# A change to a kernel

A Trainium2 kernel in Tile. Each change is traced through the code before it is run; then its result is given, and at the end why.

## The inputs

From the reference program:

~~~python
kernel_name = 'mk_prb_d1_jaxref_r2_d10c29'
_drawn_inputs = setup_inputs
def setup_inputs(seed: int=0):
    np.random.seed(seed)
    _w = jnp.asarray
    def _L0_attn_setup():
        import jax, jax.numpy as jnp
        import numpy as np
        B, S, D, H = (4, 1024, 512, 16)
        HD = D // H
        key = jax.random.key(seed)
        ks = jax.random.split(key, 5)
        s = 1.0 / np.sqrt(D)
        return {'x': jax.random.normal(ks[0], (B, S, D), dtype=jnp.float32), 'W_attn': jax.random.normal(ks[1], (D, 3 * D), dtype=jnp.float32) * s, 'b_attn': jnp.zeros((3 * D,), dtype=jnp.float32), 'W_proj': jax.random.normal(ks[2], (D, D), dtype=jnp.float32) * s, 'b_proj': jnp.zeros((D,), dtype=jnp.float32)}
    _L0_attn_in = _L0_attn_setup()
    def _L0_ffn_setup():
        import jax, jax.numpy as jnp
        import numpy as np
        BLOCK = 16
        _GRID = jnp.array([0.0, 0.5, 1.0, 1.5, 2.0, 3.0, 4.0, 6.0], dtype=jnp.float32)
        _MID = jnp.array([0.25, 0.75, 1.25, 1.75, 2.5, 3.5, 5.0], dtype=jnp.float32)
        def fp4_quant_dequant(x):
            shape = x.shape
            xb = x.reshape(shape[:-1] + (shape[-1] // BLOCK, BLOCK))
            scale = jnp.max(jnp.abs(xb), axis=-1, keepdims=True) / 6.0
            scale = jnp.maximum(scale, jnp.float32(1e-12))
            xn = xb / scale
            idx = jnp.searchsorted(_MID, jnp.abs(xn))
            q = _GRID[idx] * jnp.sign(xn) * scale
            return q.reshape(shape)
        def fp4_linear(x, w):
            xq = fp4_quant_dequant(x)
            wq = fp4_quant_dequant(w)
            return jnp.einsum('bsk,nk->bsn', xq, wq)
        key = jax.random.key(seed)
        k1, k2, k3, k4 = jax.random.split(key, 4)
        H, I = (512, 1408)
        x = jax.random.normal(k1, (4, 2048, H), dtype=jnp.float32)
        w_gate = jax.random.normal(k2, (I, H), dtype=jnp.float32) * 0.02
        w_up = jax.random.normal(k3, (I, H), dtype=jnp.float32) * 0.02
        w_down = jax.random.normal(k4, (H, I), dtype=jnp.float32) * 0.02
        return {'x': x, 'w_gate': w_gate, 'w_up': w_up, 'w_down': w_down}
    _L0_ffn_in = _L0_ffn_setup()
    _d = {'L0_attn_x': _L0_attn_in['x'], 'L0_attn_W_attn': _L0_attn_in['W_attn'], 'L0_attn_b_attn': _L0_attn_in['b_attn'], 'L0_attn_W_proj': _L0_attn_in['W_proj'], 'L0_attn_b_proj': _L0_attn_in['b_proj'], 'L0_ffn_w_gate': _L0_ffn_in['w_gate'], 'L0_ffn_w_up': _L0_ffn_in['w_up'], 'L0_ffn_w_down': _L0_ffn_in['w_down']}
    _x0 = _d['L0_attn_x']
    _d['L0_attn_x'] = jax.random.normal(jax.random.fold_in(jax.random.key(seed), 1), (8, 1024, 512), dtype=_x0.dtype)
    del _x0
    return _d
def setup_inputs(seed=0):
    import zlib
    import numpy as np
    out = dict(_drawn_inputs(seed))
    spreads = {'L0_attn_b_attn': (0.0, 0.1), 'L0_attn_b_proj': (0.0, 0.1)}
    factors = {}
    for name, (base, spread) in spreads.items():
        noise = np.random.default_rng([zlib.crc32(name.encode()), seed]).standard_normal(out[name].shape)
        drawn = base * np.exp(spread * noise) if base else spread * noise
        out[name] = jnp.asarray(drawn.astype(out[name].dtype))
    for name, factor in factors.items():
        out[name] = (out[name] * factor).astype(out[name].dtype)
    return out
~~~

## The kernel

This version passes the check below. Parts that the changes do not touch are left out, as marked.

~~~python
import itertools
from contextlib import ExitStack
import concourse.bass as bass
import concourse.tile as tile
from concourse import mybir
from concourse.masks import make_causal_mask, make_identity
from concourse._compat import with_exitstack
F32 = mybir.dt.float32
F32R = mybir.dt.float32r
BF16 = mybir.dt.bfloat16
I32 = mybir.dt.int32
AF = mybir.ActivationFunctionType
ALU = mybir.AluOpType
AX = mybir.AxisListType
PSUM = bass.MemoryType.PSUM
DRAM = bass.MemoryType.DRAM
P = 128
HEADS = 16
BLOCK = 16
# ... lines 20 to 34 left out
):
    nc = tc.nc
    B, S, D = x.shape
    I = w_gate.shape[0]
    HD = D // HEADS
    NC = D // P
    NI = I // P
    NT = S // P
    QT = 2
    QW = QT * P
    HPC = P // HD
    HU = 2
    NU = HEADS // HU
    assert NU == NT
    QG = 4
# ... lines 50 to 55 stand in the diff
    const = ctx.enter_context(tc.tile_pool(name="const", bufs=1))
    p1 = ctx.enter_context(tc.tile_pool(name="p1", bufs=1))
    p2 = ctx.enter_context(tc.tile_pool(name="p2", bufs=2))
    p3 = ctx.enter_context(tc.tile_pool(name="p3", bufs=3))
    p4 = ctx.enter_context(tc.tile_pool(name="p4", bufs=4))
# ... lines 61 to 67 stand in the diff
    mask = const.tile([P, P], F32, name="mask")
    make_causal_mask(nc, mask, mask_val=MASKED)
    power = const.tile([P, 1], F32, name="power")
    nc.gpsimd.memset(power, -0.5)
    pick_f = p1.tile([P, HPC, P], F32, name="full")
# ... lines 73 to 79 left out
    zeros = p1.tile([P, W], F32, name="high")
# ... lines 81 to 87 left out
    bv = const.tile([P, NC], F32, name="bv")
    bp = const.tile([P, D], F32, name="bp")
    wgT = const.tile([P, NC, I], F32, name="wgT")
    wuT = const.tile([P, NC, I], F32, name="wuT")
    wdT = const.tile([P, NI, D], F32, name="wdT")
# ... lines 93 to 99 stand in the diff
            waiting_list.append(self)
        def now(self):
            if self.action is not None:
# ... lines 103 to 112 stand in the diff
            self.cols = itertools.cycle(range(0, src.shape[2], 2 * P))
            self.loaded = []
        def load(self):
            if self.count is not None:
                self.count -= 1
                if self.count < 0:
                    return
            col = next(self.cols)
            w = self.pool.tile([P, NC, 2 * P], F32, name=self.name)
            nc.sync.dma_start(out=w, in_=self.src[:, :, col : col + 2 * P])
            self.loaded.append(w)
        def take(self):
            return self.loaded.pop(0)
    ring_a = Ring(p2, "wa", wa_in, B * NT // QT * 3 * D // (2 * P))
    ring_p = Ring(p1, "wp", wp_in)
    def load_biases():
        nc.sync.dma_start(out=bv, in_=b_attn[2 * D : 3 * D].rearrange("(c p) -> p c", p=P))
        nc.sync.dma_start(out=bp, in_=b_proj.partition_broadcast(P))
        wide = p1.tile([P, NC, P], F32, name="xqT")
# ... lines 132 to 169 stand in the diff
            rows, cols = src.shape
            for r in range(0, rows, P):
                for c in range(0, cols, CW):
                    pieces.append((src, dst, r, c, min(CW, cols - c)))
        def load(src, dst, r, c, w):
            raw = p3.tile([P, CW], F32, name="hid")[:, :w]
            nc.sync.dma_start(out=raw, in_=src[r : r + P, c : c + w])
# ... lines 177 to 193 stand in the diff
    def normed(tl):
        xt = tl.xt
        stats = p4.tile([P, 6], F32, name="stats")
        mv = p4.tile([P, 2], F32, name="mv")
        rstd = p4.tile([P, 1], F32, name="rstd")
        nc.vector.bn_stats(stats, xt)
# ... lines 200 to 249 stand in the diff
                            pq[:, j, :],
                            lhsT=wa[:, c, j * P : (j + 1) * P],
                            rhs=xnT[:, c, :],
                            start=(c == 0),
                            stop=(c == NC - 1),
# ... lines 255 to 257 left out
                full = p1.tile([P, 2, QW], F32, name="full")
                for j in range(2):
                    nc.scalar.activation(
                        full[:, j, :],
                        pq[:, j, :],
                        AF.Identity,
# ... lines 264 to 284 stand in the diff
                        pv[:, i, :],
                        lhsT=xnT[:, c, i * P : (i + 1) * P],
                        rhs=wa[:, c, :],
                        start=(c == 0),
                        stop=(c == NC - 1),
                    )
            ring_a.load()
# ... lines 292 to 303 stand in the diff
            tl = p5.tile([P, HU, W], F32R, name=name)
            for g, piece in enumerate(pieces):
                nc.sync.dma_start(
                    out=tl.bitcast(F32)[g * HD : (g + 1) * HD],
                    in_=un.batch.qk[s, piece, f, r0 * HD : (r0 + HU) * HD, h * W : (h + 1) * W].rearrange(
# ... lines 309 to 314 left out
            v = p4.tile([P, QG, HU * HD], F32, name="vs")
# ... lines 316 to 320 left out
    def maxima(un):
        NK = QG * HU
        neg = p2.tile([P, 3, NK], F32, name="neg")
        for t in range(NT):
            Q, i = t // QG, t % QG
            for r in range(HU):
# ... lines 327 to 333 stand in the diff
                        rhs=un.ks[h][:, r, :n],
                        start=True,
                        stop=True,
# ... lines 337 to 344 stand in the diff
        by_head = lambda a: a.rearrange("p (i r) -> p r i", r=HU)
        nc.vector.tensor_copy(high, neg[:, :2, :])
# ... lines 347 to 359 stand in the diff
            Later(2.5, load)
        def load():
            un.shT = shifts[un.n % 2]
            for q in range(2):
# ... lines 364 to 372 stand in the diff
            waiting = []
            sums = [p1.tile([P, W], F32, name=f"sum{r}") for r in range(HU)]
            def summed(group):
                for r in range(HU):
# ... lines 377 to 387 stand in the diff
                    nc.tensor.matmul(
                        y[row : row + HD, q0:],
                        lhsT=un.vs[h][:, jj, r * HD : (r + 1) * HD],
                        rhs=pr[:, q0:],
                        start=(j < 2),
                        stop=(j >= last - 1),
# ... lines 394 to 407 stand in the diff
                    nc.tensor.matmul(
                        w[:, q0:],
                        lhsT=un.ks[h][:, r, jj * P : (jj + 1) * P],
                        rhs=un.qs[Q][:, r, q0:],
                        start=False,
                        stop=True,
# ... lines 414 to 419 stand in the diff
                            in_=pr[:, q0 : q0 + P],
                            compare_op=ALU.is_ge,
                            fill=0.0,
                            base=0,
# ... lines 424 to 442 stand in the diff
                    nc.tensor.matmul(
                        z[row : row + HD, :],
                        lhsT=ones,
                        rhs=sums[r][:, half * W // 2 : (half + 1) * W // 2],
                        start=True,
                        stop=True,
# ... lines 449 to 459 stand in the diff
                    nc.sync.dma_start(
                        out=un.batch.y[part, f, rows, Q * W : (Q + 1) * W],
                        in_=yu[part * HU * HD : (part + 1) * HU * HD, :],
                    )
                for g in range(2 * HU):
# ... lines 465 to 525 stand in the diff
                    Later(4.0, lambda following=following: load(following))
                for i0, w in chunks:
                    yield Job(tl, i0, w)
        stream = jobs()
        older = []
        while True:
            pair = [job for job in (next(stream, None), next(stream, None)) if job is not None]
            if not pair and not older:
# ... lines 534 to 546 stand in the diff
                if not pair:
# ... lines 548 to 554 stand in the diff
    def finish(tl):
        t = tl.t
        def load_part():
            tl.stored.now()
            part = p3.tile([P, D], F32, name="res")
            nc.sync.dma_start(out=part, in_=tl.part)
            return part
        cols = slice(t * P, (t + 1) * P)
        parts = []
        for part in range(2):
            yT = p1.tile([P, NC, P], F32, name=f"yT{part}")
            nc.sync.dma_start(out=yT, in_=tl.batch.y[part, :, :, cols].rearrange("f p t -> p f t"))
            parts.append(yT)
        yT, more = parts
        inv = p1.tile([P, NC, P], F32, name="inv_y")
        heads = tl.batch.inverses.rearrange("(f u) q r t -> q u r f t", u=HPC // HU)
        for r in range(HPC):
            nc.sync.dma_start(
# ... lines 573 to 584 stand in the diff
                nc.tensor.matmul(po, lhsT=yT[:, c, :], rhs=wp[:, c, :], start=(c == 0), stop=(c == NC - 1))
# ... lines 586 to 595 stand in the diff
            self.v = dram.tile([NT, P, D], F32, name="v_kept")
            self.y = dram.tile([2, NC, P, S], F32, name="y_kept")
            self.sums = dram.tile([NU, 2, 2 * HU, W // 2], F32, name="sums_kept")
            self.inverses = dram.tile([NU, 2, HU, W], F32, name="inv_kept")
    class Job:
        def __init__(self, tl, i0, w):
            self.tl, self.i0, self.w = tl, i0, w
# ... lines 603 to 637 stand in the diff
    def begin(n):
        tl = tiles[n]
        if tl.t == 0:
            batches.append(Batch())
# ... lines 642 to 648 stand in the diff
        nc.sync.dma_start(out=bqk, in_=b_attn[0 : 2 * D].rearrange("(s c p) -> p s c", p=P, c=NC))
# ... lines 650 to 658 stand in the diff
        for un in units:
            un.batch = None
        for n in range(3):
            units[n].batch = batches[0]
        ring_p.load()
        for n, h in ((0, 0), (0, 1), (1, 0)):
# ... lines 665 to 675 stand in the diff
            if n == N - AHEAD + 1:
                for half in range(2):
                    wp = p2.tile([P, NC, 2 * P], F32, name="wa")
                    nc.sync.dma_start(out=wp, in_=wp_in[:, :, half * 2 * P : (half + 1) * 2 * P])
                    resident.append(wp)
            streams = []
# ... lines 682 to 685 left out
            def loads(n=n):
                if n + 1 < N:
                    load_half(units[n + 1], 1)
                if n + 2 < N:
                    load_half(units[n + 2], 0)
                if n + 1 < N:
# ... lines 692 to 701 stand in the diff
                part = (PIECES - EARLY) / LAG * 0.5
                streams.append((up_to(weights_steps, part, late), part))
# ... lines 704 to 718 stand in the diff
_INS = [
# ... lines 720 to 729 left out
def kernel(**inputs):
# ... lines 731 to 737 left out
    for name in _INS:
        a = _np.ascontiguousarray(inputs[name])
        arrays[f"in_{name}_dram"] = a
        args.append(nc.dram_tensor(f"in_{name}_dram", a.shape, _mybir.dt.from_np(a.dtype), kind="ExternalInput").ap())
    for i, (shape, dtype) in enumerate(_OUTS):
        dt = _mybir.dt.from_np(_np.dtype(dtype))
        args.append(nc.dram_tensor(f"out_{i}_dram", shape, dt, kind="ExternalOutput").ap())
# ... lines 745 to 749 left out
~~~

## The check

Each version is built for the chip and then run in the instruction-level simulator with its race detector on. The run must end, and the outputs must be finite and agree with the reference within bounds. A version can fail by a data race, a semaphore race, a deadlock, NaN or inf, wrong values, a read of memory that it has not written, or a refusal by the build. The simulator fills memory that was never written with NaN and refuses most reads of bytes that still belong to an earlier tile. Tile gives a tile its slot at its first write; tiles of one tag take their slots in the order in which the code first writes them, while other ready work may be reordered; a deadlock over slots is found when the kernel is built.

## Change 1, to the kernel above

~~~diff
--- before.py
+++ after.py
@@ -50,6 +50,10 @@
     W = QG * P
     AHEAD = 10
     LAG = 8
+    SPREAD = 1.4
+    HOP = 0.15
+    TABLE = 1.3
+    AHEAD_OF_OTHERS = 0.3
     SCALE = HD**-0.5
     CW = 4 * P
     chunks = [(c, min(CW, I - c)) for c in range(0, I, CW)]
@@ -61,7 +65,7 @@
     p5 = ctx.enter_context(tc.tile_pool(name="p5", bufs=5))
     p8 = ctx.enter_context(tc.tile_pool(name="p8", bufs=8))
     dram = ctx.enter_context(tc.tile_pool(name="dram", bufs=4, space=DRAM))
-    ps_g = ctx.enter_context(tc.tile_pool(name="ps_g", bufs=6, space=PSUM))
+    ps_g = ctx.enter_context(tc.tile_pool(name="ps_g", bufs=1, space=PSUM))
     ps_a = ctx.enter_context(tc.tile_pool(name="ps_a", bufs=1, space=PSUM))
     ident = const.tile([P, P], F32, name="ident")
     make_identity(nc, ident)
@@ -93,7 +97,22 @@
     wa_in = w_attn.rearrange("(c p) f -> p c f", p=P)
     wp_in = w_proj.rearrange("(c p) f -> p c f", p=P)
     clock = [0.0]
+    free = {"act": 0.0, "dve": 0.0, "pool": 0.0}
+    table = [None]
     waiting_list = []
+    def on(engine, us, after=0.0):
+        free[engine] = max(free[engine], clock[0], after + HOP) + us
+        return free[engine]
+    def act(columns, after=0.0, function="other"):
+        if function == "other":
+            function = table[0]
+        switch = TABLE if function != table[0] else 0.0
+        table[0] = function
+        return on("act", 0.1 + 0.00095 * columns + switch, after)
+    def dve(us, after=0.0):
+        return on("dve", us, after)
+    def pool(us, after=0.0):
+        return on("pool", us, after)
     class Later:
         def __init__(self, us, action):
             self.due, self.action = clock[0] + us, action
@@ -103,10 +122,29 @@
                 action, self.action = self.action, None
                 action()
     def passed(us):
-        clock[0] += us
-        for entry in [e for e in waiting_list if e.due <= clock[0]]:
-            waiting_list.remove(entry)
-            entry.now()
+        end = clock[0] + us
+        while True:
+            due = [e for e in waiting_list if e.due <= end]
+            if not due:
+                break
+            first = min(due, key=lambda e: e.due)
+            waiting_list.remove(first)
+            clock[0] = max(clock[0], first.due)
+            first.now()
+        clock[0] = end
+    class Banks:
+        def __init__(self):
+            self.tiles = [ps_g.tile([P, W], F32, name=f"bank{k}") for k in range(6)]
+            self.at = [0.0] * 6
+        def when(self, count):
+            return sorted(self.at)[count - 1] if count else 0.0
+        def take(self):
+            k = self.at.index(min(self.at))
+            self.at[k] = float("inf")
+            return k, self.tiles[k]
+        def back(self, k, time):
+            self.at[k] = time
+    banks = Banks()
     class Ring:
         def __init__(self, pool, name, src, count=None):
             self.pool, self.name, self.src, self.count = pool, name, src, count
@@ -132,38 +170,81 @@
         nc.vector.tensor_copy(wide, bv.unsqueeze(2).broadcast_to([P, NC, P]))
         for half in range(2):
             wp = ring_p.take()
-            pb = ps_g.tile([P, 2 * P], F32, name="g")
+            k, bank = banks.take()
+            pb = bank[:, : 2 * P]
             for c in range(NC):
                 nc.tensor.matmul(pb, lhsT=wide[:, c, :], rhs=wp[:, c, :], start=(c == 0), stop=(c == NC - 1))
             cols = slice(half * 2 * P, (half + 1) * 2 * P)
             nc.vector.tensor_tensor(bp[:, cols], pb, bp[:, cols], ALU.add)
             ring_p.load()
-    def quantised(src, w, xs, spreader=None):
-        nb = w // BLOCK
-        blocks = lambda a: a.rearrange("p (n e) -> p n e", e=BLOCK)
-        spread = lambda a: a.unsqueeze(2).broadcast_to([P, nb, BLOCK])
-        scale = p4.tile([P, CW // BLOCK], F32, name="scale")[:, :nb]
-        inv = p4.tile([P, CW // BLOCK], F32, name="inv")[:, :nb]
-        nc.vector.tensor_reduce(scale, blocks(src), AX.X, ALU.max, apply_absolute_value=True)
-        nc.vector.tensor_scalar(scale, scale, 1.0 / 6.0, 1e-12, ALU.mult, ALU.max)
-        nc.vector.reciprocal(inv, scale)
-        nc.vector.tensor_scalar_mul(inv, inv, 1.0 - 2.0**-24)
-        step = p1.tile([P, CW], F32, name="step")[:, :w]
-        spreader = spreader or nc.vector
-        spreader.tensor_tensor(blocks(xs), blocks(src), spread(inv), ALU.mult)
-        nc.vector.tensor_scalar(
-            step.bitcast(I32), xs.bitcast(I32), 0x7F800000, None, ALU.bitwise_and
-        )
-        nc.vector.tensor_scalar(step, step, 1.0, 1.5 * 2.0**22, ALU.max, ALU.mult)
-        nc.vector.tensor_tensor(xs, xs, step, ALU.add)
-        nc.vector.tensor_tensor(xs, xs, step, ALU.subtract)
-        spreader.tensor_tensor(blocks(xs), blocks(xs), spread(scale), ALU.mult)
-        return xs
-    def transposed(dst, src, n, engine):
-        pt = ps_g.tile([P, 512], F32, name="g")
+            passed(1.8)
+            banks.back(k, dve(0.4))
+    running = []
+    class Quantised:
+        def __init__(self, src, w, xs, after=0.0, helper=False):
+            while len(running) > 1:
+                running[0].done()
+            running.append(self)
+            self.out, self.end = xs, 0.0
+            self.left = []
+            start = max(0.0, after - clock[0])
+            for wide, us, engine, action in self.operations(src, w, xs, helper):
+                us = us + wide * w / CW
+                self.left.append(Later(start, lambda us=us, engine=engine, action=action: self.one(us, engine, action)))
+                start += SPREAD * us
+            self.expected = clock[0] + start
+        def one(self, us, engine, action):
+            action()
+            self.end = on(engine, us, self.end)
+        def ready(self):
+            return self.expected if any(e.action for e in self.left) else self.end
+        def done(self):
+            for entry in self.left:
+                entry.now()
+            if self in running:
+                running.remove(self)
+            return self.out
+        def operations(self, src, w, xs, helper):
+            nb = w // BLOCK
+            blocks = lambda a: a.rearrange("p (n e) -> p n e", e=BLOCK)
+            spread = lambda a: a.unsqueeze(2).broadcast_to([P, nb, BLOCK])
+            scale = p4.tile([P, CW // BLOCK], F32, name="scale")[:, :nb]
+            inv = p4.tile([P, CW // BLOCK], F32, name="inv")[:, :nb]
+            step = p2.tile([P, CW], F32, name="step")[:, :w]
+            spreader, name, cost = (nc.gpsimd, "pool", 1.1) if helper else (nc.vector, "dve", 0.68)
+            def scales():
+                nc.vector.tensor_scalar(scale, scale, 1.0 / 6.0, 1e-12, ALU.mult, ALU.max)
+                nc.vector.reciprocal(inv, scale)
+                nc.vector.tensor_scalar_mul(inv, inv, 1.0 - 2.0**-24)
+            def powers():
+                nc.vector.tensor_scalar(
+                    step.bitcast(I32), xs.bitcast(I32), 0x7F800000, None, ALU.bitwise_and
+                )
+                nc.vector.tensor_scalar(step, step, 1.0, 1.5 * 2.0**22, ALU.max, ALU.mult)
+            return [
+                (
+                    0.65,
+                    0.0,
+                    "dve",
+                    lambda: nc.vector.tensor_reduce(
+                        scale, blocks(src), AX.X, ALU.max, apply_absolute_value=True
+                    ),
+                ),
+                (0.15, 0.55, "dve", scales),
+                (cost, 0.0, name, lambda: spreader.tensor_tensor(blocks(xs), blocks(src), spread(inv), ALU.mult)),
+                (0.9, 0.0, "dve", powers),
+                (0.67, 0.0, "dve", lambda: nc.vector.tensor_tensor(xs, xs, step, ALU.add)),
+                (0.67, 0.0, "dve", lambda: nc.vector.tensor_tensor(xs, xs, step, ALU.subtract)),
+                (cost, 0.0, name, lambda: spreader.tensor_tensor(blocks(xs), blocks(xs), spread(scale), ALU.mult)),
+            ]
+    def transposed(dst, src, n):
+        k, bank = banks.take()
         for i in range(n):
-            nc.tensor.transpose(pt[:, i * P : (i + 1) * P], src[:, i * P : (i + 1) * P], ident)
-        engine(dst, pt[:, : n * P].rearrange("p (n e) -> p n e", e=P))
+            nc.tensor.transpose(bank[:, i * P : (i + 1) * P], src[:, i * P : (i + 1) * P], ident)
+        nc.scalar.copy(dst, bank[:, : n * P].rearrange("p (n e) -> p n e", e=P))
+        end = act(n * P, clock[0] + 0.11 * n)
+        banks.back(k, end)
+        return end
     def weights_quantised():
         pieces = []
         for src, dst in ((w_gate, wgT), (w_up, wuT), (w_down, wdT)):
@@ -177,17 +258,17 @@
             return raw
         loaded = [load(*piece) for piece in pieces[:2]]
         done = []
+        yield 0.0, clock[0] + 4.0, 0
         for k, piece in enumerate(pieces):
             if k + 2 < len(pieces):
                 loaded.append(load(*pieces[k + 2]))
             raw = loaded.pop(0)
-            done.append((piece, quantised(raw, piece[4], raw, nc.gpsimd)))
-            yield 0.0
-            if k > 0 or k == len(pieces) - 1:
-                for (_, dst, r, c, w), wq in done[: 2 if k == len(pieces) - 1 else 1]:
-                    transposed(dst[:, c // P : (c + w) // P, r : r + P], wq, w // P, nc.scalar.copy)
-                done.pop(0)
-            yield 0.5
+            done.append((piece, Quantised(raw, piece[4], raw, helper=k < EARLY)))
+            while len(done) > (1 if k + 1 < len(pieces) else 0):
+                (_, dst, r, c, w), wq = done.pop(0)
+                yield 0.0, wq.ready(), 1
+                transposed(dst[:, c // P : (c + w) // P, r : r + P], wq.done(), w // P)
+                yield 0.11 * w / P, 0.0, 0, 0.5
     def load_tokens(tl):
         tl.xt = p2.tile([P, D], F32, name="xt")
         nc.sync.dma_start(out=tl.xt, in_=x[tl.b, tl.t * P : (tl.t + 1) * P, :])
@@ -200,50 +281,55 @@
         nc.vector.bn_aggr(mv, stats)
         nc.vector.tensor_scalar_add(rstd, mv[:, 1:2], EPS)
         nc.gpsimd.tensor_tensor(rstd, rstd, power, ALU.pow)
+        yield 0.0, pool(0.6, dve(1.05)), 0
         nc.vector.tensor_scalar(xt, xt, mv[:, 0:1], rstd, ALU.subtract, ALU.mult)
+        tl.ready = dve(0.6)
         if tl.n >= NT:
-            tl.xs = quantised(xt, D, p1.tile([P, CW], F32, name="xs"))
+            tl.xs = Quantised(xt, D, p1.tile([P, CW], F32, name="xs"))
     def prepare(tl):
         i = tl.t % QT
         if i == 0:
             tl.batch.xnT = p1.tile([P, NC, QW], F32, name="xnT")
-        transposed(tl.batch.xnT[:, :, i * P : (i + 1) * P], tl.xt, NC, nc.scalar.copy)
-        yield 0.5
+        yield 0.0, tl.ready, 1
+        end = transposed(tl.batch.xnT[:, :, i * P : (i + 1) * P], tl.xt, NC)
+        yield 0.45, 0.0, 0
         if tl.n >= NT:
             yield from keep_quantised(tl, tl.xs)
         if tl.n + 2 < N:
             load_tokens(tiles[tl.n + 2])
         if tl.n + 1 < N:
-            normed(tiles[tl.n + 1])
+            yield from normed(tiles[tl.n + 1])
         if i == QT - 1:
-            yield from project(tl.batch, tl.t // QT)
+            yield from project(tl.batch, tl.t // QT, end)
     def prepare_late(tl):
         xt = p3.tile([P, D], F32, name="res")
         nc.sync.dma_start(out=xt, in_=x[tl.b, tl.t * P : (tl.t + 1) * P, :])
         tl.xt = xt
-        yield 0.5
-        normed(tl)
-        xq = quantised(tl.xt, D, tl.xt)
-        yield 2.0
+        yield 0.0, clock[0] + 4.0, 0
+        yield from normed(tl)
+        xq = Quantised(tl.xt, D, tl.xt, tl.ready)
         yield from keep_quantised(tl, xq)
     kept = []
     stored = []
     def settle(entries):
         while entries:
-            entries.pop().now()
+            entries.pop(0).now()
     def keep_quantised(tl, xq):
+        yield 0.0, xq.ready(), 1
         settle(kept)
         xqT = p1.tile([P, NC, P], F32, name="xqT")
-        transposed(xqT, xq, NC, nc.scalar.copy)
+        end = transposed(xqT, xq.done(), NC)
         tl.xq = dram.tile([P, NC, P], F32, name="xq_kept", bufs=AHEAD + LAG + 4)
-        kept.append(Later(2.0, lambda: nc.sync.dma_start(out=tl.xq, in_=xqT)))
-        yield 0.5
-    def project(batch, g):
+        kept.append(Later(end - clock[0] + 0.5, lambda: nc.sync.dma_start(out=tl.xq, in_=xqT)))
+        yield 0.45, 0.0, 0
+    def project(batch, g, after):
         xnT = batch.xnT
+        yield 0.0, after, 1
         for s in range(2):
             for f in range(0, NC, 2):
                 wa = ring_a.take()
-                pq = ps_g.tile([P, 2, QW], F32, name="g")
+                k, bank = banks.take()
+                pq = bank.rearrange("p (j t) -> p j t", j=2)
                 for j in range(2):
                     for c in range(NC):
                         nc.tensor.matmul(
@@ -264,21 +350,27 @@
                         bias=bqk[:, s, f + j : f + j + 1],
                         scale=SCALE if s == 0 else 1.0,
                     )
+                    end = act(QW, clock[0] + 1.7 * (j + 1))
+                banks.back(k, end)
                 high = p1.tile([P, 2, QW], F32R, name="high")
                 low = full.bitcast(F32R)
-                nc.vector.tensor_copy(high, full)
-                nc.vector.tensor_tensor(low, full, high.bitcast(F32), ALU.subtract)
+                def split(full=full, high=high, low=low):
+                    nc.vector.tensor_copy(high, full)
+                    nc.vector.tensor_tensor(low, full, high.bitcast(F32), ALU.subtract)
+                    dve(1.1)
                 def store(s=s, f=f, high=high, low=low):
                     for piece, part in ((0, high), (1, low)):
                         nc.sync.dma_start(
                             out=batch.qk[s, piece, f : f + 2, :, g * QW : (g + 1) * QW].rearrange("f p t -> p f t"),
                             in_=part.bitcast(F32),
                         )
-                stored.append(Later(4.0, store))
-                yield 3.4
+                stored.append(Later(end - clock[0] - 0.3, split))
+                stored.append(Later(end - clock[0] + 2.0, store))
+                yield 3.44, 0.0, 1
         for f in range(0, NC, 2):
             wa = ring_a.take()
-            pv = ps_g.tile([P, QT, 2 * P], F32, name="g")
+            k, bank = banks.take()
+            pv = bank.rearrange("p (i t) -> p i t", i=QT)
             for i in range(QT):
                 for c in range(NC):
                     nc.tensor.matmul(
@@ -292,12 +384,14 @@
             settle(stored)
             v_out = p1.tile([P, QT, 2 * P], F32, name="full")
             nc.scalar.copy(v_out, pv)
+            end = act(W, clock[0] + 3.44)
+            banks.back(k, end)
             def store(f=f, v_out=v_out):
                 nc.sync.dma_start(
                     out=batch.v[g * QT : (g + 1) * QT, :, f * P : (f + 2) * P].rearrange("t p e -> p t e"), in_=v_out
                 )
-            stored.append(Later(3.0, store))
-            yield 3.4
+            stored.append(Later(end - clock[0] + 0.5, store))
+            yield 3.44, 0.0, 1
     def load_half(un, h):
         f, r0 = un.u * HU // HPC, un.u * HU % HPC
         for name, s, pieces, lst in (("qs", 0, (0, 0, 1, 1), un.qs), ("ks", 1, (0, 1, 0, 1), un.ks)):
@@ -327,7 +421,9 @@
                 k = i * HU + r
                 for h in range(Q + 1):
                     n = W if h < Q else (i + 1) * P
-                    sc = ps_g.tile([P, W], F32, name="g")
+                    bank, sc = banks.take()
+                    cost = max(0.11, n * 0.000444)
+                    end = clock[0] + cost
                     nc.tensor.matmul(
                         sc[:, :n],
                         lhsT=un.qs[Q][:, r, i * P : (i + 1) * P],
@@ -337,8 +433,11 @@
                     )
                     if h == Q:
                         nc.vector.tensor_tensor(sc[:, n - P : n], sc[:, n - P : n], mask, ALU.add)
+                        end = dve(0.3, end)
                     nc.vector.tensor_reduce(neg[:, Q + h, k : k + 1], sc[:, :n], AX.X, ALU.max, negate=True)
-                    yield n * 0.00044
+                    end = dve(0.08 + 0.00105 * n, end)
+                    banks.back(bank, end)
+                    yield cost, 0.0, 1
         nc.vector.tensor_tensor(neg[:, 1, :], neg[:, 1, :], neg[:, 2, :], ALU.min)
         high = p2.tile([P, 2, NK], F32R, name="neg_high")
         stat = p2.tile([P, 2, 2, HU, QG], F32, name="stat")
@@ -347,13 +446,14 @@
         for q in range(2):
             nc.vector.tensor_copy(stat[:, 0, q], by_head(high.bitcast(F32)[:, q, :]))
             nc.vector.tensor_tensor(stat[:, 1, q], by_head(neg[:, q, :]), stat[:, 0, q], ALU.subtract)
-        yield 0.6
         rows = 2 * 2 * NK
-        pt = ps_g.tile([P, W], F32, name="g")
+        yield 0.0, dve(1.1), 1, 0.3
+        bank, pt = banks.take()
         nc.tensor.transpose(pt[:rows, :P], stat.rearrange("p e q r i -> p (e q r i)"), ident)
         statT = p2.tile([rows, P], F32, name="statT")
         nc.scalar.copy(statT, pt[:rows, :P])
-        yield 0.3
+        end = act(P, clock[0] + 0.15)
+        banks.back(bank, end)
         def store():
             un.shift = dram.tile([2, 2, HU, W], F32, name="shift_kept")
             nc.sync.dma_start(out=un.shift.rearrange("e q r (i p) -> (e q r i) p", p=P), in_=statT)
@@ -364,9 +464,13 @@
                 for r in range(HU):
                     row = (q * HU + r) * HD
                     nc.sync.dma_start(out=un.shT.bitcast(F32)[row : row + 2, :], in_=un.shift[:, q, r, :])
-        Later(2.0, store)
+            un.ready = clock[0] + 4.0
+        Later(end - clock[0] + 0.5, store)
+        yield 0.15, 0.0, 0, 0.3
     def weigh(un):
         f, r0 = un.u * HU // HPC, un.u * HU % HPC
+        emptied = 0.0
+        yield 0.0, un.ready, 2
         for Q in range(2):
             y = ps_a.tile([P, W], F32, name="y")
             last = (Q + 1) * QG - 1
@@ -377,11 +481,12 @@
                     prs = [(pr, q0) for _, s, pr, q0 in group if s == r]
                     if group[0][0] == 0:
                         nc.gpsimd.tensor_tensor(sums[r], prs[0][0], prs[1][0], ALU.add)
+                        pool(1.35)
                     else:
                         for pr, q0 in prs:
+                            pool(0.1 + (W - q0) * 0.0024)
                             nc.gpsimd.tensor_tensor(sums[r][:, q0:], sums[r][:, q0:], pr[:, q0:], ALU.add)
             def weighted():
-                spent = 0.35
                 for j, r, pr, q0 in waiting:
                     h, jj = j // QG, j % QG
                     row = (j % 2 * HU + r) * HD
@@ -394,14 +499,14 @@
                         skip_group_check=True,
                         tile_position=(0, row),
                     )
-                    spent += (W - q0) * 0.00044
-                return spent
+                return 0.3 + (W - min(q0 for _, _, _, q0 in waiting)) * 0.0017
+            ready = 0.0
             for j in range(last + 1):
                 h, jj = j // QG, j % QG
                 q0 = jj * P if h == Q else 0
                 fresh = []
                 for r in range(HU):
-                    w = ps_g.tile([P, W], F32, name="g")
+                    bank, w = banks.take()
                     nc.tensor.matmul(
                         w[:, q0:], lhsT=pick[:, Q * HU + r, :], rhs=un.shT[:, q0:], start=True, stop=False
                     )
@@ -414,6 +519,9 @@
                     )
                     pr = p8.tile([P, W], F32, name="pr")
                     nc.scalar.activation(pr[:, q0:], w[:, q0:], AF.Exp)
+                    cost = max(0.22, (W - q0) * 0.00089)
+                    end = act(W - q0, clock[0] + cost * (r + 1), "exp")
+                    banks.back(bank, end)
                     if h == Q:
                         nc.gpsimd.affine_select(
                             out=pr[:, q0 : q0 + P],
@@ -424,19 +532,26 @@
                             pattern=[[1, P]],
                             channel_multiplier=-1,
                         )
+                        end = pool(0.37, end)
                     if j == 1 and q0 > 0:
                         nc.gpsimd.memset(pr[:, :q0], 0.0)
+                        end = pool(0.2)
                     fresh.append((j, r, pr, 0 if j < 2 else q0))
-                yield (W - q0) * 0.00044 * 4
                 if j % 2 == 0 and waiting:
-                    yield weighted()
+                    yield 2 * cost, max(ready, emptied), 0
+                    yield weighted(), 0.0, 2
                     waiting = []
+                else:
+                    yield 2 * cost, 0.0, 2 if j < last else 0
                 waiting += fresh
+                ready = end
                 if j % 2 == 1:
                     summed(waiting)
-            yield 0.8
-            spent = weighted()
-            z = ps_g.tile([P, W // 2], F32, name="g")
+            added = free["pool"]
+            yield 0.0, max(ready, emptied), 0
+            yield weighted(), added, 1
+            bank, full_z = banks.take()
+            z = full_z[:, : W // 2]
             for r in range(HU):
                 for half in range(2):
                     row = (r * 2 + half) * HD
@@ -449,11 +564,13 @@
                         skip_group_check=True,
                         tile_position=(0, row),
                     )
-            yield spent + 0.45
-            yu = p2.tile([P, W], F32, name="yu")
+            yu = p1.tile([P, W], F32, name="yu")
             nc.scalar.copy(yu, y)
+            emptied = act(W)
             zs = p2.tile([P, W // 2], F32, name="zs")
             nc.scalar.copy(zs, z)
+            end = act(W // 2, clock[0] + 0.65)
+            banks.back(bank, end)
             def store(Q=Q, yu=yu, zs=zs):
                 rows = slice(r0 * HD, (r0 + HU) * HD)
                 for part in range(2):
@@ -465,61 +582,77 @@
                     nc.sync.dma_start(out=un.batch.sums[un.u, Q, g : g + 1, :], in_=zs[g * HD : g * HD + 1, :])
                 if Q == 1:
                     Later(8.0, invert)
-            Later(4.0, store)
-            yield 0.0
+            Later(end - clock[0] + 0.5, store)
+            yield 0.65, 0.0, 2
         def invert():
             flat = HU * S // P
             z = p2.tile([P, flat], F32, name="z")
             nc.sync.dma_start(out=z, in_=un.batch.sums[un.u].rearrange("q g (p e) -> (q g p) e", e=flat))
-            nc.vector.reciprocal(z, z)
             inverses = un.batch.inverses[un.u].rearrange("q r (p e) -> (q r p) e", e=flat)
-            Later(12.0, lambda: nc.sync.dma_start(out=inverses, in_=z))
+            Later(5.0, lambda: nc.vector.reciprocal(z, z))
+            Later(8.0, lambda: nc.sync.dma_start(out=inverses, in_=z))
     def load(tl):
         tl.xqT = p3.tile([P, NC, P], F32, name="xqT_in")
         nc.sync.dma_start(out=tl.xqT, in_=tl.xq)
+        tl.there = clock[0] + 4.0
     def network(tiles):
+        emptied = [0.0]
         def turn(job):
+            yield 0.0, job.hq.ready(), 1
             job.hqT = p2.tile([P, CW // P, P], F32, name="hqT")
-            transposed(job.hqT[:, : job.w // P, :], job.hq, job.w // P, nc.scalar.copy)
-            yield 0.5
+            job.turned = transposed(job.hqT[:, : job.w // P, :], job.hq.done(), job.w // P)
+            yield 0.11 * job.w / P, 0.0, 0
         def down(job):
             tl = job.tl
+            yield 0.0, max(job.turned, emptied[0] if job.i0 == 0 else 0.0), 0
             if job.i0 == 0:
                 tl.acc = ps_a.tile([P, D], F32, name="acc")
                 tl.xr = p3.tile([P, D], F32, name="res")
                 nc.sync.dma_start(out=tl.xr, in_=x[tl.b, tl.t * P : (tl.t + 1) * P, :])
-                nc.gpsimd.tensor_tensor(tl.xr, tl.xr, bp, ALU.add)
+                def with_bias():
+                    nc.gpsimd.tensor_tensor(tl.xr, tl.xr, bp, ALU.add)
+                    pool(1.35)
+                tl.biased = Later(6.0, with_bias)
             for j in range(job.w // P):
                 i = job.i0 // P + j
                 nc.tensor.matmul(
                     tl.acc, lhsT=job.hqT[:, j, :], rhs=wdT[:, i, :], start=(i == 0), stop=(i == NI - 1)
                 )
+                if i == NI - 1:
+                    xr = tl.xr
+                    tl.biased.now()
+                    nc.vector.tensor_tensor(xr, tl.acc, xr, ALU.add)
+                    emptied[0] = dve(0.7, clock[0] + 0.86)
+                    tl.part = dram.tile([P, D], F32, name="part_kept", bufs=NT + 8)
+                    tl.stored = Later(
+                        emptied[0] - clock[0] + 1.0, lambda: nc.sync.dma_start(out=tl.part, in_=xr)
+                    )
                 if j % 2 == 1 or j == job.w // P - 1:
-                    yield 0.86 * (j % 2 + 1)
-            if i == NI - 1:
-                xr = tl.xr
-                nc.vector.tensor_tensor(xr, tl.acc, xr, ALU.add)
-                tl.part = dram.tile([P, D], F32, name="part_kept", bufs=NT + 8)
-                tl.stored = Later(8.0, lambda: nc.sync.dma_start(out=tl.part, in_=xr))
-            yield 0.1
+                    yield 0.86 * (j % 2 + 1), 0.0, 0
         def product(job, wT):
-            job.g = ps_g.tile([P, CW], F32, name="g")
+            yield 0.0, job.tl.there, 1
+            job.bank, g = banks.take()
+            job.g = g[:, : job.w]
             for c in range(NC):
                 nc.tensor.matmul(
-                    job.g[:, : job.w],
+                    job.g,
                     lhsT=job.tl.xqT[:, c, :],
                     rhs=wT[:, c, job.i0 : job.i0 + job.w],
                     start=(c == 0),
                     stop=(c == NC - 1),
                 )
-                if c % 2 == 1:
-                    yield 1.7 * job.w / CW
+                if c == 1:
+                    yield 1.72 * job.w / CW, 0.0, 0
         def gated(job):
             job.hid = p3.tile([P, CW], F32, name="hid")[:, : job.w]
-            nc.scalar.activation(job.hid, job.g[:, : job.w], AF.Silu)
+            nc.scalar.activation(job.hid, job.g, AF.Silu)
+            job.gated = act(job.w, clock[0] + 1.72 * job.w / CW, "silu")
+            banks.back(job.bank, job.gated)
         def hidden(job):
-            nc.vector.tensor_tensor(job.hid, job.hid, job.g[:, : job.w], ALU.mult)
-            job.hq = quantised(job.hid, job.w, job.hid)
+            nc.vector.tensor_tensor(job.hid, job.hid, job.g, ALU.mult)
+            end = dve(0.65, max(job.gated, clock[0] + 1.72 * job.w / CW))
+            banks.back(job.bank, end)
+            job.hq = Quantised(job.hid, job.w, job.hid, end)
         def jobs():
             for tl, following in zip(tiles, tiles[1:] + [None]):
                 if following is not None:
@@ -534,13 +667,16 @@
                 return
             for job in pair:
                 yield from product(job, wgT)
-            for job in pair:
-                gated(job)
+                if job is pair[-1]:
+                    for each in pair:
+                        gated(each)
+                yield 1.72 * job.w / CW, 0.0, 0
             if older:
                 yield from down(older[0])
             for k, job in enumerate(pair):
                 yield from product(job, wuT)
                 hidden(job)
+                yield 1.72 * job.w / CW, 0.0, 0
                 if k == 0 and older[1:]:
                     yield from turn(older[1])
             if older[1:]:
@@ -548,7 +684,6 @@
                     yield from turn(older[1])
                 yield from down(older[1])
             if pair:
-                yield 0.5
                 yield from turn(pair[0])
             older = pair
     resident = []
@@ -573,12 +708,14 @@
                 out=inv[r * HD : (r + 1) * HD],
                 in_=heads[t // QG, r // HU, r % HU, :, t % QG * P : (t % QG + 1) * P].partition_broadcast(HD),
             )
+        part = load_part() if tl.part is not None else None
+        yield 0.0, clock[0] + 6.0, 0, 1.0
         nc.vector.tensor_tensor(yT, yT, more, ALU.add)
         nc.vector.tensor_tensor(yT, yT, inv, ALU.mult)
-        yield 3.0
-        part = load_part() if tl.part is not None else None
+        yield 0.0, dve(1.4), 1, 1.0
         for half in range(2):
-            po = ps_g.tile([P, 2 * P], F32, name="g")
+            k, bank = banks.take()
+            po = bank[:, : 2 * P]
             cols = slice(half * 2 * P, (half + 1) * 2 * P)
             wp = resident[half] if resident else ring_p.take()
             for c in range(NC):
@@ -586,10 +723,15 @@
             if not resident:
                 ring_p.load()
             if part is None:
+                while tl.stored is None:
+                    yield 0.0, clock[0] + 1.0, 0
                 part = load_part()
+                yield 0.0, clock[0] + 4.0, 0
             nc.vector.tensor_tensor(part[:, cols], po, part[:, cols], ALU.add)
-            yield 1.7
-        Later(6.0, lambda: nc.sync.dma_start(out=out[tl.b, t * P : (t + 1) * P, :], in_=part))
+            end = dve(0.42, clock[0] + 1.72)
+            banks.back(k, end)
+            yield 1.72, 0.0 if resident else clock[0] + 6.0, 1
+        Later(end - clock[0] + 0.5, lambda: nc.sync.dma_start(out=out[tl.b, t * P : (t + 1) * P, :], in_=part))
     class Batch:
         def __init__(self):
             self.qk = dram.tile([2, 2, NC, P, S], F32, name="qk_kept")
@@ -603,35 +745,62 @@
     class Tile:
         def __init__(self, n):
             self.n, self.b, self.t = n, n // NT, n % NT
-            self.part = None
+            self.part, self.stored, self.ready, self.there = None, None, 0.0, 0.0
     class Unit:
         def __init__(self, n):
             self.n, self.b, self.u = n, n // NU, n % NU
-            self.qs, self.ks, self.vs, self.shT = [], [], [], None
-    def run(step):
-        for cost in step:
+            self.qs, self.ks, self.vs, self.shT, self.ready = [], [], [], None, 0.0
+    def merge(streams):
+        live = [Stream(total, steps) for total, steps in ((t, s) for s, t in streams)]
+        while live:
+            least = min(s.share() for s in live)
+            start = lambda s: max(s.ready, banks.when(s.banks))
+            near = [s for s in live if s.share() - least < AHEAD_OF_OTHERS] or live
+            now = [s for s in near if start(s) <= clock[0] + 0.05]
+            if now:
+                s = min(now, key=Stream.share)
+            else:
+                s = min(near, key=start)
+                if start(s) == float("inf"):
+                    s = min(live, key=start)
+                if start(s) > clock[0]:
+                    passed(start(s) - clock[0])
+            if not s.step():
+                live.remove(s)
+    class Stream:
+        def __init__(self, total, steps):
+            self.total, self.steps = total, steps
+            self.done, self.ready, self.banks = 0.0, 0.0, 0
+        def share(self):
+            return self.done / self.total
+        def step(self):
+            said = next(self.steps, None)
+            if said is None:
+                return False
+            cost, self.ready, self.banks = said[:3]
+            self.done += said[-1] if len(said) > 3 else cost
             passed(cost)
-    def merge(streams):
-        live = [[0.0, total, step] for step, total in streams]
-        while live:
-            s = min(live, key=lambda s: s[0] / s[1])
-            try:
-                cost = next(s[2])
-                s[0] += cost
-                passed(cost)
-            except StopIteration:
-                live.remove(s)
-    def up_to(step, total, over=[0.0]):
+            return True
+    def run(steps):
+        merge([(steps, 1.0)])
+    def up_to(steps, total, over=[0.0]):
         total += over[0]
         spent = 0.0
+        if steps in said_last:
+            yield (0.0,) + said_last[steps]
         while spent < total:
-            cost = next(step, None)
-            if cost is None:
+            said = next(steps, None)
+            if said is None:
+                said_last.pop(steps, None)
                 return
-            spent += cost
-            yield cost
+            said_last[steps] = said[1:3]
+            spent += said[-1] if len(said) > 3 else said[0]
+            yield said
         over[0] = total - spent
+    said_last = {}
     N = B * NT
+    PIECES = sum((w.shape[0] // P) * -(-w.shape[1] // CW) for w in (w_gate, w_up, w_down))
+    EARLY = PIECES // 2
     tiles = [Tile(n) for n in range(N)]
     units = [Unit(n) for n in range(N)]
     batches = []
@@ -642,7 +811,13 @@
         tl.batch = batches[tl.b]
         return prepare(tl)
     with tc.manual_schedule(
-        engines={mybir.EngineType.PE, mybir.EngineType.Activation, mybir.EngineType.SP}
+        engines={
+            mybir.EngineType.PE,
+            mybir.EngineType.Activation,
+            mybir.EngineType.DVE,
+            mybir.EngineType.Pool,
+            mybir.EngineType.SP,
+        }
     ):
         load_tokens(tiles[0])
         load_tokens(tiles[1])
@@ -650,9 +825,7 @@
         nc.vector.tensor_scalar_mul(bqk[:, 0, :], bqk[:, 0, :], SCALE)
         ring_a.load()
         ring_a.load()
-        normed(tiles[0])
-        PIECES = sum((w.shape[0] // P) * -(-w.shape[1] // CW) for w in (w_gate, w_up, w_down))
-        EARLY = PIECES // 2
+        run(normed(tiles[0]))
         weights_steps = weights_quantised()
         head = itertools.chain(*[begin(n) for n in range(NT)])
         merge([(head, 10.7 * NT), (up_to(weights_steps, EARLY * 0.5, [0.0]), EARLY * 0.5)])
@@ -665,11 +838,11 @@
             load_half(units[n], h)
         load_values(units[0])
         net = network(tiles)
-        TILE = sum(2 * 3.4 * w / CW + w / P * 0.86 + 0.85 for _, w in chunks)
+        TILE = sum(4 * 1.72 * w / CW + w / P * 0.97 for _, w in chunks)
         def first_maxima():
-            yield 3.0
+            yield 0.0, clock[0] + 6.0, 1
             yield from maxima(units[0])
-        merge([(itertools.chain(begin(NT), begin(NT + 1)), 22.0), (first_maxima(), 8.0)])
+        merge([(itertools.chain(begin(NT), begin(NT + 1)), 22.0), (first_maxima(), 4.7)])
         load_biases()
         late = [0.01]
         for n in range(N):
@@ -692,10 +865,10 @@
                     load_values(units[n + 1])
             Later(1.0, loads)
             if n + AHEAD < N:
-                streams.append((begin(n + AHEAD), 21.5 if n % QT == QT - 1 else 4.0))
+                streams.append((begin(n + AHEAD), 21.6 if n % QT == QT - 1 else 3.0))
             if n >= LAG + 2:
-                streams.append((finish(tiles[n - LAG - 2]), 6.4))
-            streams.append((weigh(units[n]), 18.0))
+                streams.append((finish(tiles[n - LAG - 2]), 5.5))
+            streams.append((weigh(units[n]), 17.5))
             if n >= LAG:
                 streams.append((up_to(net, TILE), TILE))
             else:
@@ -704,15 +877,15 @@
                 if n == LAG - 1:
                     Later(20.0, lambda: load(tiles[0]))
                 for tl in tiles[n * NT // LAG : (n + 1) * NT // LAG]:
-                    streams.append((prepare_late(tl), 1.5))
+                    streams.append((prepare_late(tl), 0.5))
             if n + 1 < N:
-                streams.append((maxima(units[n + 1]), 7.0))
+                streams.append((maxima(units[n + 1]), 6.0))
             merge(streams)
         for n in range(N, N + LAG):
             some = [finish(tiles[m]) for m in ([n - LAG - 2] if n == N else []) + [n - LAG - 1]]
-            merge([(up_to(net, TILE), TILE), (itertools.chain(*some), 6.4 * len(some))])
+            merge([(up_to(net, TILE), TILE), (itertools.chain(*some), 5.5 * len(some))])
         end = finish(tiles[N - 1])
-        passed(next(end))
+        next(end), next(end), next(end)
         run(net)
         run(end)
         passed(100.0)
~~~

### Trace

1. Hunks in order.
 - New cost constants.
 - `ps_g` goes from bufs=6 to bufs=1.
 - Cost models `act`, `dve` and `pool` are added; `passed` fires entries by due time.
 - `Banks` makes six fixed tiles `bank0` to `bank5`.
 - `Quantised` turns quantisation into seven `Later` actions; `step` moves p1 to p2, `yu` p2 to p1.
 - `weights_quantised` yields readiness before transposing.
 - `normed` becomes a generator; `settle` pops from the front.
 - `project` delays its DVE split; `weigh`, `network` and `finish` use banks and readiness.
 - `merge` and `up_to` are rewritten, and `Stream` is added.
 - `manual_schedule` now also lists DVE and Pool.

2. PSUM. Each bank is `[P, W]` F32, 512 × 4 = 2048 bytes, one bank. Six plus `y` and `acc` gives 8, which is all of PSUM. The tiles are created once and never released, so reuse is ordered by tracked accesses in program order.

3. Can `take` hand out a held bank? It sets `inf` until `back`. `project`, `weigh`, `maxima` and `transposed` call `back` before their next yield. `product` holds one per job, two for a pair until `gated`; `finish` can hold one in its waiting loop. Three of six at most, so `min(self.at)` is finite.

4. Accumulation bits. The Trainium skill's PSUM page says a first matmul clears bits over a whole bank for the written quadrants. In `pq`, group j=0 has all its c steps before j=1 starts, so the lost bits no longer matter. In `z` each `row` is its own 32-partition quadrant. Readers use only columns written: `sc[:, :n]`, `w[:, q0:]`, `pt[:rows, :P]`. No stale read.

5. SBUF. `step` adds 512 × 4 = 2 KiB per partition and `yu` gives 2 KiB back. Net zero.

6. Quantisation. At most one older entry survives `while len(running) > 1`, plus the new one, so two `step` slots suffice and four `scale`/`inv` slots are ample. `done` runs `left` in order, and every transpose calls `.done()` first, so scale, powers, add and subtract precede the read. GpSimd operands `xs`, `src`, `inv`, `scale` are SBUF, so the ban on PSUM for that engine is respected. `xs` (one slot) is transposed in `keep_quantised` before `normed` of the next tile creates another.

7. Late `split`. `high` and `low` are written by `split`, then read by `store`; `stored` holds split before store and `pop(0)` keeps that order. The earlier `pop()` would have reversed it. The split is due at `end - 0.3`, the store at `end + 2.0`, so the clock keeps the order too.

8. Slot cycle on `hid` (p3, three slots). At k=1 `load(*pieces[3])` is the fourth tile, while piece 0's transposes are emitted only after `yield 0.0, wq.ready(), 1`. SP is therefore held at that DMA, and other streams may emit work needing later SP DMAs ahead of the releasing transposes. Can it close a cycle?

9. First window by clock. `run(normed(tiles[0]))` ends near 1.95. Weights load pieces 0 and 1, then wait until 5.95. The head transposes tile 0 at 2.55 and tile 1 near 5.4, and requests tile 3 near 5.85. At 5.95 pieces 2 and 3 are requested. Q0 is expected 1.4 × 5.79 = 8.1 later, at 14.06. Project step 0 comes at 7.65, step 1 at 11.09, ending at 14.53. There the weights are ready and have the lower share, so piece 0's transposes precede step 2, the first step needing a `wa` requested after the held DMA. Q0's last action is due near 12.5, before step 1's split at about 14.7. No cycle here.

10. Middle trips. Some of the following windows open about 4 after the quantisation they await was created, with a few µs to its release. With piece 5's load near 18.85, steps 3 and 4 use `wa` tiles requested earlier, and Q2's DVE work (about 20.6) precedes step 3's split (about 22.4). When a window meets tile preparation (load near 30.5), Q4's DVE work ends near 31.8 and the transposes are due at 34.3, while `bn_stats` on the newly requested tile is emitted only after 35.1. Each closes, by one or two µs. These are hand estimates, and some lines of `project` are left out.

11. Later iterations take about two pieces each. The previous quantisation is long finished, so `ready()` is in the past; the zero-cost yield leaves the stream at least share and its transposes follow at once.

12. `shT`. `weigh` yields `un.ready`, which is 0.0 if `load` has not run, and then reads `un.shT`. Maxima yields sum to about 4.9 against 6.0, so that stream should end before `weigh`. For the first unit, `load_biases` passes 3.6 against roughly 3.4 needed. Thin, but it appears to close.

13. `finish` waiting for `tl.stored`. Network yields per job are 4 × 1.72 × w/CW + 0.97 × w/P, exactly `TILE`. In the tail, iteration n finishes tile n−LAG−1 while the network pays for tile n−LAG; its down work lags by a pair of jobs, under one tile of three. The loop ends. For the last tile, three `next(end)` calls, `run(net)`, then `run(end)`: at most one bank is held meanwhile.

14. `res` (three slots). An output part, a residual and the following part or residual are the most seen live; `tl.stored.now()` flushes a residual before its part is reloaded. `acc` (one slot) is read by the DVE add emitted in the same step as its last matmul.

15. Weighing. Data order is tracked in program order, so values and races look sound. The riskiest new access is the `hid` load emitted before the transposes that free its slot, with DVE and Pool now in fixed order; the lines closing it are `wq.ready()` and the share choice in `merge`, on narrow timing. The forecast is a pass, with a slot deadlock at build as the main alternative.

Verdict before the run: it passes the check (chance of passing: 64 in 100).

### Result

The version deadlocked.

~~~text
DeadlockException: Deadlock detected!
Tile hid_464 (needed by I-465, InstDMACopy from kernel.py::257) is waiting for a slot of tag 'hid' (without tag= or offset=, a tile's tag is its name) of pool 'p3' (bufs=3); all of that tag's slots are held by hid_388, hid_410, hid_445.
Tile full_509 (needed by I-510, InstActivation from kernel.py::346) is waiting for a slot of tag 'full' (without tag= or offset=, a tile's tag is its name) of pool 'p1' (bufs=1); all of that tag's slots are held by full_485.
If the tiles on a line above must be live at the same time, raise bufs= for their tag or give some of them another tag.
  line 918, in kernel: with _tile.TileContext(nc) as tc:
~~~

## Trying a fix

The message's hid_464, via I-465, is step 8's held load: hid_388, hid_410 and hid_445 fill p3. The full_509 activation (I-510) awaits full_485's store, likely behind it on SP. Steps 9 to 11 trusted modelled timing; the load must instead follow the transposes of piece k-1, whose slot it will take.

~~~diff
--- before.py
+++ after.py
@@ -261,6 +261,4 @@
         yield 0.0, clock[0] + 4.0, 0
         for k, piece in enumerate(pieces):
-            if k + 2 < len(pieces):
-                loaded.append(load(*pieces[k + 2]))
             raw = loaded.pop(0)
             done.append((piece, Quantised(raw, piece[4], raw, helper=k < EARLY)))
@@ -270,4 +268,6 @@
                 transposed(dst[:, c // P : (c + w) // P, r : r + P], wq.done(), w // P)
                 yield 0.11 * w / P, 0.0, 0, 0.5
+            if k + 2 < len(pieces):
+                loaded.append(load(*pieces[k + 2]))
     def load_tokens(tl):
         tl.xt = p2.tile([P, D], F32, name="xt")
~~~

Each load now follows the transposes that free its slot. Pieces k, k+1 and k+2 then fill exactly three slots, and two pieces are still loaded when the next iteration pops one. The load advances no modelled clock, so yields, bank choices and Later times stay as they were. Space is unchanged. The remaining risk is a second cycle hidden by this one, in the later units where DVE and Pool are also in fixed order. Chance of passing: 80 in 100.

The patched version passed the check.

The run confirms that issuing the load later removes the deadlock; it does not show the closing leg, and the patched version was not run on a chip. The patch cures the fault for the check and gives up the earlier issue of those loads. "Each load now follows the transposes that free its slot" is false of pieces 0, 1 and 2, which take fresh slots. hid_464 is also not the load of piece 3 that step 8 names. Pieces 0 and 1 are requested back to back, and pieces 2 and 3 with only the scratch tiles of one quantisation between them, while hid_388, hid_410 and hid_445 are 22 and 35 numbers apart. The blocked load is thus the same statement at a later piece.

## Why change 1 failed

The slot rule given with the check decides the case: what frees a slot must not depend on work queued behind the DMA that waits for it. Before the change the load also came first, but quantisation was emitted at once, DVE and Pool were outside `manual_schedule`, and one `yield 0.0` preceded the transposes. In the numbering of the message full_485 comes after I-465, so its store stands behind that load on SP, and I-510 waits for that store. The remaining leg, from there to the transposes that free hid_388, on DVE or on PE, is not named, and lines 255 to 257 of `project` are left out.

On a chip. The build stops while the instructions are being ordered, so no program exists and nothing reaches a chip.

The trace in hindsight. Step 8 found the right place and asked the right question. Steps 9 and 10 then closed it with estimated clock times. The window of step 9 is not the one reported; step 10 is false where it says of the later ones: "Each closes, by one or two µs." That assumed that emission times from a cost model, summed by hand, would keep every dependent instruction on the safe side, in a fixed order on five engines.

The traced legs were the `wa` loads, the DVE splits and, in step 10, the token-tile load with its `bn_stats`. The `full` slot was not followed: p1 has one slot, `low` is a bitcast of `full`, and its `store` is an SP DMA. These lines are printed. The structural fact, a load issued before the transposes that free its slot with a readiness yield between, needed no timing.

Step 15 named this access as the riskiest, yet ranked the deadlock as the alternative. The patched version moves only that load and passes, so no second fault was hidden from the check.

To carry over. When a change fixes the issue order of more engines and puts a readiness yield between a DMA load and the instructions that free its slot, follow every tile whose slot another instruction waits for and whose release needs a later DMA on that same queue, and do not close the cycle with microsecond estimates.
